# A change to a kernel

A Trainium2 kernel in raw Bass. Each change is traced through the code before it is run; then its result is given, and at the end why.

## The inputs

From the reference program:

~~~python
kernel_name = 'mk_sandwich_d1_jaxref_r4_5beb32'
_drawn_inputs = setup_inputs
def setup_inputs(seed: int=0):
    np.random.seed(seed)
    _w = jnp.asarray
    def _L0_attn_setup():
        import jax, jax.numpy as jnp
        import numpy as np
        B, S, D = (2, 512, 256)
        H, P = (16, 64)
        NUM_OUT = 256
        key = jax.random.key(seed)
        ks = jax.random.split(key, 9)
        sc = 0.05
        return {'x': jax.random.normal(ks[0], (B, S, D), jnp.float32), 'q_w': jax.random.normal(ks[1], (H, P, D), jnp.float32) * sc, 'q_b': jax.random.normal(ks[2], (H, 1, P), jnp.float32) * sc, 'k_w': jax.random.normal(ks[3], (H, P, D), jnp.float32) * sc, 'k_b': jax.random.normal(ks[4], (H, 1, P), jnp.float32) * sc, 'v_w': jax.random.normal(ks[5], (H, P, D), jnp.float32) * sc, 'v_b': jax.random.normal(ks[6], (H, 1, P), jnp.float32) * sc, 'l_w': jax.random.normal(ks[7], (NUM_OUT, P * H), jnp.float32) * sc, 'l_b': jax.random.normal(ks[8], (1, NUM_OUT), jnp.float32) * sc}
    _L0_attn_in = _L0_attn_setup()
    def _L0_ffn_setup():
        import jax, jax.numpy as jnp
        import numpy as np
        DIM = 256
        def _reference_tuple_inner(x, W_r, W_k, W_v, mu_r, mu_k):
            B, T, C = x.shape
            x_prev = jnp.concatenate([jnp.zeros((B, 1, C), x.dtype), x[:, :-1, :]], axis=1)
            xr = mu_r * x + (1.0 - mu_r) * x_prev
            xk = mu_k * x + (1.0 - mu_k) * x_prev
            r = jax.nn.sigmoid(jnp.einsum('btc,dc->btd', xr, W_r))
            k = jnp.einsum('btc,dc->btd', xk, W_k)
            k_act = jnp.square(jax.nn.relu(k))
            out = r * jnp.einsum('btc,dc->btd', k_act, W_v)
            new_state = x[:, -1, :]
            return (out, new_state)
        key = jax.random.key(seed)
        ks = jax.random.split(key, 6)
        B, T, C = (8, 512, DIM)
        x = jax.random.normal(ks[0], (B, T, C), dtype=jnp.float32)
        s = 1.0 / np.sqrt(C)
        W_r = jax.random.uniform(ks[1], (C, C), jnp.float32, -s, s)
        W_k = jax.random.uniform(ks[2], (C, C), jnp.float32, -s, s)
        W_v = jax.random.uniform(ks[3], (C, C), jnp.float32, -s, s)
        mu_r = jax.random.uniform(ks[4], (C,), jnp.float32)
        mu_k = jax.random.uniform(ks[5], (C,), jnp.float32)
        return {'x': x, 'W_r': W_r, 'W_k': W_k, 'W_v': W_v, 'mu_r': mu_r, 'mu_k': mu_k}
    _L0_ffn_in = _L0_ffn_setup()
    _d = {'L0_attn_x': _L0_attn_in['x'], 'L0_attn_q_w': _L0_attn_in['q_w'], 'L0_attn_q_b': _L0_attn_in['q_b'], 'L0_attn_k_w': _L0_attn_in['k_w'], 'L0_attn_k_b': _L0_attn_in['k_b'], 'L0_attn_v_w': _L0_attn_in['v_w'], 'L0_attn_v_b': _L0_attn_in['v_b'], 'L0_attn_l_w': _L0_attn_in['l_w'], 'L0_attn_l_b': _L0_attn_in['l_b'], 'L0_ffn_W_r': _L0_ffn_in['W_r'], 'L0_ffn_W_k': _L0_ffn_in['W_k'], 'L0_ffn_W_v': _L0_ffn_in['W_v'], 'L0_ffn_mu_r': _L0_ffn_in['mu_r'], 'L0_ffn_mu_k': _L0_ffn_in['mu_k']}
    _x0 = _d['L0_attn_x']
    _d['L0_attn_x'] = jax.random.normal(jax.random.fold_in(jax.random.key(seed), 1), (8, 1024, 256), dtype=_x0.dtype)
    del _x0
    return _d
def setup_inputs(seed=0):
    import zlib
    import numpy as np
    out = dict(_drawn_inputs(seed))
    spreads = {}
    factors = {}
    for name, (base, spread) in spreads.items():
        noise = np.random.default_rng([zlib.crc32(name.encode()), seed]).standard_normal(out[name].shape)
        drawn = base * np.exp(spread * noise) if base else spread * noise
        out[name] = jnp.asarray(drawn.astype(out[name].dtype))
    for name, factor in factors.items():
        out[name] = (out[name] * factor).astype(out[name].dtype)
    return out
~~~

## The kernel

This version passes the check below. Parts that the changes do not touch are left out, as marked.

~~~python
from contextlib import ExitStack
import concourse.bass as bass
from concourse import mybir
F32 = mybir.dt.float32
F32R = mybir.dt.float32r
ALU = mybir.AluOpType
ACT = mybir.ActivationFunctionType
AX = mybir.AxisListType
P = 128
HALF = 512
EPS = 1e-5
def attention_ffn_block(nc, x, wqk, bqk, wv, vb, wl, lb, ffn, mu, out, v_scr, c_scr):
    tokens, D = x.shape
    PAIRS = wqk.shape[0] - 1
    HP = PAIRS * P
    Dh = P // 2
    S = 1024
    B = tokens // S
    KT = S // P
    DC = D // P
    SLOTS = B * PAIRS
    assert PAIRS == 8 and KT == 8 and DC == 2 and S == 2 * HALF and B >= 3
    x_tiles = x.rearrange("(n p) d -> n p d", p=P)
# ... lines 24 to 26 left out
    with ExitStack() as ctx:
        def sb(name, shape, dt=F32):
            return ctx.enter_context(nc.sbuf_tensor(name, shape, dt))
        def sem(name):
            return ctx.enter_context(nc.semaphore(name))
# ... lines 32 to 35 left out
        q_st = sb("q_st", [P, 2, 2, S], F32R)
        k_st = sb("k_st", [P, 2, 2, S], F32R)
        k_sw = sb("k_sw", [P, 2, 2, S], F32R)
        e_ring = sb("e_ring", [P, 4, S])
        qk_f = sb("qk_f", [P, 2, HALF])
# ... lines 41 to 46 left out
        c_in = sb("c_in", [P, PAIRS, P])
        c_hi, c_lo = sb("c_hi", [P, PAIRS, P], F32R), sb("c_lo", [P, PAIRS, P], F32R)
# ... lines 49 to 52 left out
        att = sb("att", [P, D])
        x1 = sb("x1", [P, 2, D])
        y_t = sb("y_t", [P, DC, P + 1])
        mix = sb("mix", [P, 2, DC, P])
        mix_hi, mix_lo = sb("mix_hi", [P, 2, DC, P], F32R), sb("mix_lo", [P, 2, DC, P], F32R)
        k_sq = sb("k_sq", [P, DC, P])
        ka_hi, ka_lo = sb("ka_hi", [P, DC, P], F32R), sb("ka_lo", [P, DC, P], F32R)
        gate, ff = sb("gate", [P, D]), sb("ff", [P, D])
        l_bias = sb("l_bias", [P, D])
# ... lines 62 to 68 stand in the diff
        stats = sb("stats", [P, 4, 6])
        mean_var = sb("mean_var", [P, 4, 2])
# ... lines 71 to 75 left out
        score = [ctx.enter_context(nc.psum_tensor(f"score{h}", [P, S], F32)) for h in range(2)]
        context = ctx.enter_context(nc.psum_tensor("context", [P, S], F32))
        side = [ctx.enter_context(nc.psum_tensor(f"side{j}", [P, HALF], F32)) for j in range(2)]
        def sems(names):
            return [sem(n) for n in names.split()]
        bias_dma, wv_dma, wl_dma, ffn_dma, pool_ready, wv_high, wv_split, weights_high, weights_split = sems(
# ... lines 82 to 84 left out
        first_v_dma = sems("first_v_dma0 first_v_dma1")
        first_moments, first_power, first_norm, first_t, first_high, first_low, first_v, first_out = sems(
            "first_moments first_power first_norm first_t first_high first_low first_v first_out")
        scores_done, context_done, xn_transposed, v_done, qk_done = sems(
# ... lines 89 to 98 stand in the diff
        x_in_dma, w_raw_dma, x_res_dma, c_in_dma, v_pair_dma, v_out_dma, q_dma = sems(
            "x_in_dma w_raw_dma x_res_dma c_in_dma v_pair_dma v_out_dma q_dma")
# ... lines 101 to 107 stand in the diff
        AHEAD = {
            "pe": ((context_done, 2), (xn_transposed, 1), (v_done, 2), (qk_done, 4), (att_done, 1),
                   (y_transposed, 1), (ffr_done, 1), (ffv_done, 1)),
            "dve": ((in_step, len(IN)), (post_step, len(POST)), (mix_step, len(MIX)), (tail_step, 2 * len(TAIL))),
# ... lines 112 to 115 left out
        sp_passed, pool_passed, act_passed, dve_passed = sems("sp_passed pool_passed act_passed dve_passed")
        def exp_at(i, kt, h):
            return i * 16 + (kt * 2 + h + 3)
        def context_at(i, kt):
            return i * 8 + (kt + 3)
        def in_at(i, step):
            return i * len(IN) + (IN.index(step) + 1 + len(IN))
        def post_at(n, step):
            return n * len(POST) + (POST.index(step) + 1 + len(POST))
        def mix_at(n, step):
            return n * len(MIX) + (MIX.index(step) + 1 + len(MIX))
        def tail_at(n, step):
            return n * len(TAIL) + (TAIL.index(step) + 1 + 2 * len(TAIL))
        def ff_at(n, step):
            return n * len(FF) + (FF.index(step) + 1)
# ... lines 131 to 136 stand in the diff
        def qk_at(n, u):
            return n * 4 + (u + 5)
# ... lines 139 to 144 left out
        def walk(fori, first_tiles, slot, last_slot):
# ... lines 146 to 158 left out
            first = SLOTS - 8
            with fori(0, 3) as q:
                for par in range(2):
# ... lines 162 to 171 stand in the diff
            return slice(h * Dh, (h + 1) * Dh)
        raw = e_ring[:, :, :].rearrange("p a c -> p (a c)")
        raw_wl = raw[:, 0:2 * S].rearrange("p (g d) -> p g d", d=D)
        raw_ffn = raw[:, 2 * S:2 * S + 3 * DC * D].rearrange("p (w c) -> p w c", w=3)
        raw_x = raw[:, 2 * S:4 * S].rearrange("p (t d) -> p t d", d=D)
        def first_tile(t):
# ... lines 178 to 183 stand in the diff
            for s, n in AHEAD["sp"]:
                sp.sem_inc(s, n)
# ... lines 186 to 215 left out
            def move_k(n, par, c):
                sp.wait_ge(lo_done, lo_at(n, 2 + c))
                sp.sem_inc(sp_passed, 1)
                for dst, src in ((k_st, k_sw), (k_sw, k_st)):
                    sp.dma_start(dst[Dh:P, par, 0, halves(c)].bitcast(F32),
                                 src[0:Dh, par, 0, halves(c)].bitcast(F32)).then_inc(k_dma[c], 16)
# ... lines 222 to 235 stand in the diff
                sp.dma_start(e_ring[:, 0:2, :], wl).then_inc(wl_dma, 16)
                for t in range(KT):
                    sp.wait_ge(first_out, 2 * t + 2)
# ... lines 239 to 247 left out
                move_k(0, 0, 0)
            def slot(s):
                if s.pre:
# ... lines 251 to 259 stand in the diff
                    sp.sem_inc(sp_passed, 1)
                if s.more:
                    load_v(s.i + 1, 1 - s.par)
# ... lines 263 to 271 stand in the diff
            sp.wait_ge(c_out_dma, 16 * (SLOTS + 1))
        @block.gpsimd
        def _(pool):
# ... lines 275 to 278 left out
            pool.memset(not_first[:, :], 1.0)
            pool.memset(ident[:, :], 0.0).then_inc(pool_ready, 1)
# ... lines 281 to 287 stand in the diff
            def power(row, sem_, at, done, n):
                pool.wait_ge(sem_, at)
                pool.sem_inc(pool_passed, 1)
                pool.tensor_tensor(var_eps[:, row:row + 1], mean_var[:, row, 1:2], eps[:, :], ALU.add).then_inc(done, 1)
# ... lines 292 to 295 left out
            def split_w(n):
                pool.wait_ge(w_hi_done, n + 1)
                pool.sem_inc(pool_passed, 1)
                pool.wait_ge(qk_done, qk_at(n - 1, 3))
# ... lines 300 to 309 stand in the diff
                    pool.sem_inc(pool_passed, 1)
                for h, done in enumerate((lo_first, lo_done)):
                    rows = head_rows(h)
# ... lines 313 to 320 left out
            def scale_v(s, kt):
                pool.wait_ge(inv_done, s.i * 8 + (kt + 1))
                pool.sem_inc(pool_passed, 1)
                if kt == 0:
                    pool.wait_ge(v_pair_dma, s.i * 16 + 16)
                    pool.sem_inc(pool_passed, 1)
                pool.tensor_tensor(v_scaled[:, kt % 2, :].rearrange("p (h c) -> p h c", h=2),
                                   v_pair[:, s.par, kt, :].rearrange("p (h c) -> p h c", h=2),
# ... lines 329 to 335 stand in the diff
                low(c_lo[:, :, :], c_in[:, :, :], c_hi[:, :, :]).then_inc(c_lo_done, 1)
            def split_ka(n):
                pool.wait_ge(tail_step, tail_at(n, "high"))
                pool.sem_inc(pool_passed, 1)
                low(ka_lo[:, :, :], k_sq[:, :, :], ka_hi[:, :, :]).then_inc(ka_lo_done, 1)
            def split_mix(n):
                pool.wait_ge(mix_step, mix_at(n, "high"))
                pool.sem_inc(pool_passed, 1)
                low(mix_lo[:, :, :, :], mix[:, :, :, :], mix_hi[:, :, :, :]).then_inc(mix_lo_done, 1)
            def first_tiles():
                for g in range(2):
# ... lines 347 to 351 left out
                    pool.wait_ge(first_power, 2 * g + 1)
# ... lines 353 to 359 stand in the diff
            def power_att(n):
                power(LN_ATT, post_step, post_at(n, "mean"), rstd_att, n)
            def power_x1(n):
                power(LN_X1, post_step, post_at(n, "x1_mean"), rstd_x1, n)
            def power_ff(n):
                power(LN_FF, tail_step, tail_at(n, "mean"), rstd_ff, n)
            def slot(s):
# ... lines 367 to 405 stand in the diff
            for s, n in AHEAD["act"]:
                act.sem_inc(s, n)
            act.wait_ge(bias_dma, 64)
            act.activation(qk_bias[:, 0, :], qk_bias[:, 0, :], ACT.Copy, scale=Dh ** -0.5).then_inc(bias_ready, 1)
            act.wait_ge(bias_ready, 1)
            def high_w(n):
                act.wait_ge(w_raw_dma, n * 16 + 16)
                act.wait_ge(qk_done, qk_at(n - 1, 3))
                act.activation(w_hi[:, :, :], w_raw[:, :, :], ACT.Copy).then_inc(w_hi_done, 1)
            def keep_xt(i, buf, t):
                act.wait_ge(in_step, in_at(i, "low"))
                act.sem_inc(act_passed, 1)
                for dst, src in ((xt_hi, xn_hi), (xt_lo, xn_lo)):
                    last = act.activation(dst[:, buf, :, bass.ts(t, P)], src[:, :, :].bitcast(F32), ACT.Copy)
                last.then_inc(xt_done, 1)
            def full_qk(n, pair, u):
                act.wait_ge(qk_done, qk_at(n, u))
                act.wait_ge(lo_done, lo_at(n, u - 2))
                act.sem_inc(act_passed, 1)
# ... lines 425 to 435 stand in the diff
                    act.wait_ge(context_done, i * 8 + (kt + 1))
# ... lines 437 to 461 stand in the diff
                act.wait_ge(c_out_dma, i * 16 + 16)
                act.activation(c_out[:, :], context[:, :], ACT.Copy).then_inc(c_out_done, 1)
            def store_context(i, b, p):
                act.wait_ge(c_out_done, i + 2)
# ... lines 466 to 470 left out
            def first_tiles():
# ... lines 472 to 474 left out
                for t in range(KT):
                    act.wait_ge(first_t, t + 1)
                    act.activation(xt_hi[:, 0, :, bass.ts(t, P)],
                                   score[t % 2][:, 0:D].rearrange("p (c t) -> p c t", c=DC),
                                   ACT.Copy).then_inc(first_high, 1)
                act.wait_ge(wl_dma, 16)
                act.activation(wl_hi[:, :, :], raw_wl, ACT.Copy).then_inc(weights_high, 1)
# ... lines 482 to 491 stand in the diff
                exps(0, 0)
# ... lines 493 to 529 stand in the diff
        @block.vector
        def _(dve):
            for s, n in AHEAD["dve"]:
                dve.sem_inc(s, n)
            dve.memset(y_t[:, :, :], 0.0)
            def high(out, full):
                return dve.tensor_copy(out, full)
# ... lines 537 to 554 left out
            def in_split(i):
# ... lines 556 to 561 left out
                low(xn_lo[:, :, :], xn, xn_hi[:, :, :]).then_inc(in_step, 1)
            def in_v(i, c):
                dve.wait_ge(v_done, v_at(i, c))
                if c == 0:
# ... lines 566 to 576 stand in the diff
                    dve.reduce_max(neg_max[:, kt % 2, h:h + 1], score[h][:, :], AX.X,
                                   negate=True).then_inc(max_done, 1)
            def inverse(i, kt):
                dve.wait_ge(exp_done, exp_at(i, kt, 1))
                dve.reciprocal(e_inv[:, kt % 2, :], e_sum[:, kt % 2, :]).then_inc(inv_done, 1)
# ... lines 582 to 588 stand in the diff
                dve.tensor_tensor(att[:, :], side[0][:, 0:D], l_bias[:, :], ALU.add).then_inc(post_step, 1)
                moments(LN_ATT, att[:, :], post_step, post_at(n, "bias"), post_at(n, "stats"))
            def post_residual(n, par):
                dve.wait_ge(rstd_att, n * 2 + 2)
                normalise(att[:, :], att[:, :], LN_ATT).then_inc(post_step, 1)
                dve.wait_ge(x_res_dma, n * 16 + 16)
                dve.wait_ge(post_step, post_at(n, "norm"))
                dve.tensor_tensor(x1[:, par, :], att[:, :], x1[:, par, :], ALU.add).then_inc(post_step, 1)
                moments(LN_X1, x1[:, par, :], post_step, post_at(n, "x1"), post_at(n, "x1_stats"))
            def post_y(n, par):
                dve.wait_ge(rstd_x1, n * 2 + 2)
                normalise(att[:, :], x1[:, par, :], LN_X1).then_inc(post_step, 1)
            def post_mix(n):
                dve.wait_ge(y_step, y_at(n, 2))
                dve.wait_ge(ffr_done, n + 1)
                dve.tensor_tensor(mix[:, 1, :, :], y_t[:, :, 1:P + 1], y_t[:, :, 0:P],
                                  ALU.subtract).then_inc(mix_step, 1)
                dve.wait_ge(mix_step, mix_at(n, "diff"))
                for w in range(2):
                    for c in range(DC):
                        last = dve.scalar_tensor_tensor(mix[:, w, c, :], mix[:, 1, c, :], mu_sb[:, w, c:c + 1],
                                                        y_t[:, c, 0:P], ALU.mult, ALU.add)
                last.then_inc(mix_step, 1)
                dve.wait_ge(mix_step, mix_at(n, "mix"))
                high(mix_hi[:, :, :, :], mix[:, :, :, :]).then_inc(mix_step, 1)
            def tail_square(n):
                dve.wait_ge(ff_step, ff_at(n, "relu"))
                dve.tensor_tensor(k_sq[:, :, :], k_sq[:, :, :], k_sq[:, :, :], ALU.mult).then_inc(tail_step, 1)
                dve.wait_ge(tail_step, tail_at(n, "square"))
                dve.wait_ge(ffv_done, n + 1)
                high(ka_hi[:, :, :], k_sq[:, :, :]).then_inc(tail_step, 1)
# ... lines 620 to 630 stand in the diff
                normalise(ff[:, :], ff[:, :], LN_FF).then_inc(tail_step, 1)
                dve.wait_ge(tail_step, tail_at(n, "norm"))
                dve.tensor_tensor(ff[:, :], ff[:, :], x1[:, par, :], ALU.add).then_inc(tail_step, 1)
            def first_tiles():
# ... lines 635 to 655 left out
                for t in range(KT):
# ... lines 657 to 660 left out
                    for c in range(2):
                        dve.wait_ge(first_v, 2 * t + c + 1)
                        dve.tensor_tensor((v_out, c_out)[t % 2][:, halves(c)], first_bank(t, c),
                                          v_bias[:, halves(c)], ALU.add).then_inc(first_out, 1)
                dve.wait_ge(weights_high, 2)
# ... lines 666 to 690 stand in the diff
                        maxima(s.i, kt + 1)
                    elif s.more:
                        maxima(s.i + 1, 0)
# ... lines 694 to 728 stand in the diff
        @block.tensor
# ... lines 730 to 739 stand in the diff
                         for t in ((a_hi, b_hi), (a_hi, b_lo), (a_lo, b_hi))]
                for k, (a, b) in enumerate(terms):
                    mm = pe.matmul(out, a, b, start=first and k == 0, stop=last and k == len(terms) - 1)
                return mm
            def transpose_xn(i):
                take(0, (in_step, in_at(i, "low")))
                pe.wait_ge(in_step, in_at(i, "norm"))
                for c in range(DC):
                    mm = pe.transpose(side[0][:, bass.ts(c, P)], x_n[:, bass.ts(c, P)], ident[:, :])
# ... lines 749 to 755 left out
            def project_qk(n, u):
                take(1, (f_done, f_at(n, u)))
                if u == 0:
                    pe.wait_ge(w_lo_done, n + 2)
                    pe.wait_ge(xt_done, (n // 8) * 8 + 1)
                w = slice((u // 2) * P, (u // 2) * P + P)
                buf = (n // 8) % 2
                split_product(side[1][:, :],
                              [(w_hi[:, k, w], w_lo[:, k, w], xt_hi[:, buf, k, halves(u % 2)],
                                xt_lo[:, buf, k, halves(u % 2)]) for k in range(DC)]).then_inc(qk_done, 1)
# ... lines 766 to 778 left out
            def weighted(i, kt):
# ... lines 780 to 782 left out
                for c in range(2):
                    for h in range(2):
                        mm = pe.matmul(context[head_rows(h), halves(c)], v_scaled[:, kt % 2, head_rows(h)],
                                       e_ring[:, (2 * kt + h) % 4, halves(c)], start=kt == 0, stop=kt == KT - 1)
# ... lines 787 to 823 stand in the diff
                pe.wait_ge(pool_ready, 2)
                def first_transpose(t):
                    pe.wait_ge(first_norm, KT + t + 1)
                    if t >= 2:
                        pe.wait_ge(first_low, t - 1)
                    for c in range(DC):
                        mm = pe.transpose(score[t % 2][:, bass.ts(c, P)], first_tile(t)[:, bass.ts(c, P)], ident[:, :])
# ... lines 831 to 834 left out
                for t in range(KT):
                    pe.wait_ge(first_low, t + 1)
                    for c in range(2):
                        if t >= 2:
                            pe.wait_ge(first_out, 2 * (t - 2) + c + 1)
                        split_product(first_bank(t, c),
                                      [(xt_hi[:, 0, k, bass.ts(t, P)], xt_lo[:, 0, k, bass.ts(t, P)],
                                        wv_hi[:, k, halves(c)], wv_lo[:, k, halves(c)])
# ... lines 843 to 895 stand in the diff
    import concourse.bacc as bacc
# ... lines 897 to 899 left out
    B, S, D = x.shape
    H, Dh, _ = f["attn_q_w"].shape
# ... lines 902 to 928 left out
~~~

## The check

Each version is built for the chip and then run in the instruction-level simulator with its race detector on. The run must end, and the outputs must be finite and agree with the reference within bounds. A version can fail by a data race, a semaphore race, a deadlock, NaN or inf, wrong values, a read of memory that it has not written, or a refusal by the build. The simulator fills memory that was never written with NaN and refuses most reads of bytes that still belong to an earlier tile. The race detector takes semaphore waits and drains, with what follows from them, as order. Queue order serves between TensorE's matmuls and transposes, except in the row-tile case below; on another engine it does not order a compute instruction's write after an earlier compute instruction's read, whatever the distance. It also counts as data races, when nothing orders them, two engines on one PSUM bank and 32-partition quadrant, reads included; two matmuls from different row tiles of one tiling mode into one bank and quadrant; and two Pool instructions in which different Q7 cores both read or both write the same 16 partitions, the cores being counted from each operand's start partition. A wait on an engine's compute instruction covers its earlier compute instructions. Most reads of SBUF or PSUM bytes last written under another tensor's name are refused, padding included.

## Change 1, to the kernel above

~~~diff
--- before.py
+++ after.py
@@ -62,7 +62,7 @@
         ident = sb("ident", [P, P])
         qk_bias = sb("qk_bias", [P, 2, PAIRS + 1])
         mu_sb = sb("mu_sb", [P, 2, DC])
-        not_first = sb("not_first", [P, KT])
+        not_first = sb("not_first", [P, KT + 1])
         neg_half = sb("neg_half", [P, 1])
         neg_max = sb("neg_max", [P, 2, 2])
         e_sum, e_inv = sb("e_sum", [P, 2, 2]), sb("e_inv", [P, 2, 2])
@@ -89,10 +89,10 @@
             "scores_done context_done xn_transposed v_done qk_done")
         att_done, y_transposed, ffk_done, ffr_done, ffv_done = sems(
             "att_done y_transposed ffk_done ffr_done ffv_done")
-        max_done, inv_done, in_step, q_hi_done, post_step, mix_step, tail_step = sems(
-            "max_done inv_done in_step q_hi_done post_step mix_step tail_step")
-        exp_done, f_done, k_hi_done, w_hi_done, xt_done, y_step, ff_step, c_out_done = sems(
-            "exp_done f_done k_hi_done w_hi_done xt_done y_step ff_step c_out_done")
+        max_done, inv_done, in_step, c_hi_done, post_step, mix_step, tail_step = sems(
+            "max_done inv_done in_step c_hi_done post_step mix_step tail_step")
+        exp_done, f_done, hi_done, w_hi_done, xt_done, y_step, ff_step, c_out_done = sems(
+            "exp_done f_done hi_done w_hi_done xt_done y_step ff_step c_out_done")
         v_scaled_done, lo_first, lo_done, w_lo_done, c_lo_done, ka_lo_done, mix_lo_done = sems(
             "v_scaled_done lo_first lo_done w_lo_done c_lo_done ka_lo_done mix_lo_done")
         rstd_in, rstd_att, rstd_x1, rstd_ff = sems("rstd_in rstd_att rstd_x1 rstd_ff")
@@ -101,7 +101,7 @@
         k_dma = sems("k_dma0 k_dma1")
         c_out_dma, out_dma = sems("c_out_dma out_dma")
         IN = "stats mean norm high low v0 v1".split()
-        POST = "high bias stats mean norm x1 x1_stats x1_mean y".split()
+        POST = "bias stats mean norm x1 x1_stats x1_mean y".split()
         MIX = "diff mix high".split()
         TAIL = "square high gate product stats mean norm out".split()
         FF = "relu exp sum".split()
@@ -131,6 +131,8 @@
         def y_at(n, step):
             return n * 2 + step
         def f_at(n, u):
+            return n * 4 + (u + 1)
+        def hi_at(n, u):
             return n * 4 + (u + 1)
         def lo_at(n, u):
             return n * 4 + (u + 3)
@@ -162,10 +164,13 @@
                     slot(Slot(q * 2 + (first + par), B - 1, q * 2 + par, par, pre=False))
             slot(Slot(first + 6, B - 1, 6, 0, pre=False))
             slot(Slot(first + 7, B - 1, 7, 1, pre=False, qk=False, more=False))
-            with fori(0, KT // 2) as q:
+            last_slot(first, first - 1, None, 1)
+            with fori(0, 3) as q:
                 for par in range(2):
-                    last_slot(q * 2 + (first + par), q * 2 + (first + par - 1), par)
-            last_slot(None, SLOTS - 1, 0)
+                    last_slot(q * 2 + (first + 1 + par), q * 2 + (first + par), q * 2 + (first - 1 + par), par)
+            last_slot(first + 7, first + 6, first + 5, 0)
+            last_slot(None, SLOTS - 1, SLOTS - 2, 1)
+            last_slot(None, None, SLOTS - 1, 0)
         def halves(c):
             return slice(c * HALF, (c + 1) * HALF)
         def head_rows(h):
@@ -178,6 +183,9 @@
             return raw_x[:, t, :]
         def first_bank(t, c):
             return side[1 - c][:, :] if t % 2 else context[:, halves(c)]
+        SIDE0, SIDE1, LAST_K, LAST_R, LAST_Y = range(5)
+        banks = [side[0][:, :], side[1][:, :], context[:, 0:HALF], context[:, HALF:S], score[0][:, 0:HALF]]
+        OUT_PARTS = ((0, 2), (2, 5), (5, 8))
         block = ctx.enter_context(nc.Block())
         @block.sync
         def _(sp):
@@ -222,14 +230,14 @@
                     sp.dma_start(dst[0:Dh, par, 1, halves(c)].bitcast(F32),
                                  src[Dh:P, par, 1, halves(c)].bitcast(F32)).then_inc(k_dma[c], 16)
             def load_post(n, par, stored):
-                sp.wait_ge(tail_step, tail_at(n - 2, "out"))
-                sp.sem_inc(sp_passed, 1)
-                sp.dma_start(x1[:, par, :], x_tiles[n]).then_inc(x_res_dma, 16)
                 sp.wait_ge(c_lo_done, n + 1)
                 sp.sem_inc(sp_passed, 1)
                 sp.wait_ge(c_out_dma, stored)
                 sp.sem_inc(sp_passed, 1)
                 sp.dma_start(c_in[:, :, :], c_scr_tiles[n]).then_inc(c_in_dma, 16)
+                sp.wait_ge(tail_step, tail_at(n - 2, "out"))
+                sp.sem_inc(sp_passed, 1)
+                sp.dma_start(x1[:, par, :], x_tiles[n]).then_inc(x_res_dma, 16)
             def first_tiles():
                 load_w(0, 0)
                 sp.wait_ge(wv_split, 1)
@@ -251,9 +259,9 @@
                     load_x(s.i)
                 if s.qk:
                     load_w(s.i + 1, s.p + 1)
-                move_k(s.i, s.par, 1)
                 if s.post:
                     load_post(s.i - 8, s.par, s.b * 128 + 16)
+                move_k(s.i, s.par, 1)
                 if s.pre:
                     store_v(s.i, s.b + 1, s.p)
                     sp.wait_ge(v_out_dma, s.i * 16 + 32)
@@ -263,9 +271,9 @@
                 if s.qk:
                     move_q(s.i + 1, 1 - s.par)
                     move_k(s.i + 1, 1 - s.par, 0)
-            def last_slot(n, o, par):
+            def last_slot(n, a, o, par):
                 if n is not None:
-                    load_post(n, par, 16 * SLOTS + 16)
+                    load_post(n, 1 - par, 16 * SLOTS + 16)
             walk(sp.Fori, first_tiles, slot, last_slot)
             sp.wait_ge(out_dma, 16 * (SLOTS + 1))
             sp.wait_ge(v_out_dma, 16 * (SLOTS - 7))
@@ -281,7 +289,7 @@
             pool.wait_ge(pool_ready, 1)
             pool.affine_select(out=ident[:, :], in_=ident[:, :], compare_op=ALU.not_equal, fill=1.0, base=0,
                                pattern=[[-1, P]], channel_multiplier=1)
-            pool.memset(not_first[:, 0:1], 0.0).then_inc(pool_ready, 1)
+            pool.memset(not_first[:, 1:2], 0.0).then_inc(pool_ready, 1)
             pool.wait_ge(pool_ready, 2)
             def low(out, full, high):
                 return pool.tensor_tensor(out, full, high.bitcast(F32), ALU.subtract)
@@ -300,10 +308,7 @@
                 pool.sem_inc(pool_passed, 1)
                 low(w_lo[:, :, :], w_raw[:, :, :], w_hi[:, :, :]).then_inc(w_lo_done, 1)
             def split_qk(n, par, u):
-                if u < 2:
-                    pool.wait_ge(q_hi_done, n * 2 + (u + 1))
-                else:
-                    pool.wait_ge(k_hi_done, n * 2 + (u - 1))
+                pool.wait_ge(hi_done, hi_at(n, u))
                 pool.sem_inc(pool_passed, 1)
                 if u == 0:
                     pool.wait_ge(q_dma, n * 32 + 32)
@@ -329,7 +334,7 @@
                                    e_inv[:, kt % 2, :].unsqueeze(2).broadcast_to([P, 2, Dh]),
                                    ALU.mult).then_inc(v_scaled_done, 1)
             def split_context(n):
-                pool.wait_ge(post_step, post_at(n, "high"))
+                pool.wait_ge(c_hi_done, n + 1)
                 pool.sem_inc(pool_passed, 1)
                 pool.wait_ge(att_done, n + 1)
                 pool.sem_inc(pool_passed, 1)
@@ -353,7 +358,7 @@
                     pool.tensor_tensor(first_rstd[:, tiles], first_eps[:, tiles], neg_half[:, :].broadcast_to([P, 4]),
                                        ALU.pow).then_inc(first_power, 1)
                 split_w(0)
-                for u in range(4):
+                for u in range(3):
                     split_qk(0, 0, u)
             def power_in(i):
                 power(LN_IN, in_step, in_at(i, "mean"), rstd_in, i)
@@ -367,39 +372,39 @@
                 n, o = s.i - 8, s.i - 9
                 for kt in range(KT):
                     scale_v(s, kt)
+                    if kt == 0 and s.tail:
+                        power_att(o)
                     if kt == 0 and s.pre:
                         power_in(s.i)
                     if kt == 0 and s.tail:
-                        split_mix(o)
+                        power_x1(o)
+                    if kt == 1:
+                        split_qk(s.i, s.par, 3)
                     if kt == 1 and s.qk:
                         split_w(s.i + 1)
-                    if kt == 2 and s.tail:
-                        split_ka(o)
                     if kt == 2 and s.post:
                         split_context(n)
-                    if kt == 5 and s.post:
-                        power_att(n)
+                    if kt == 3 and s.tail:
+                        split_mix(o)
+                    if kt == 5 and s.tail:
+                        split_ka(o)
                     if 3 <= kt <= 5 and s.qk:
                         split_qk(s.i + 1, 1 - s.par, kt - 3)
-                    if kt == 5 and s.post:
-                        power_x1(n)
                     if kt == 6 and s.tail:
                         power_ff(o)
-                    if kt == 7 and s.qk:
-                        split_qk(s.i + 1, 1 - s.par, 3)
-            def last_slot(n, o, par):
+            def last_slot(n, a, o, par):
+                if a is not None:
+                    power_att(a)
+                if o is not None:
+                    split_ka(o)
+                if a is not None:
+                    power_x1(a)
                 if n is not None:
                     split_context(n)
                 if o is not None:
-                    split_mix(o)
-                if n is not None:
-                    power_att(n)
-                if o is not None:
-                    split_ka(o)
-                if n is not None:
-                    power_x1(n)
-                if o is not None:
                     power_ff(o)
+                if a is not None:
+                    split_mix(a)
             walk(pool.Fori, first_tiles, slot, last_slot)
         @block.scalar
         def _(act):
@@ -425,11 +430,12 @@
                 act.activation(qk_f[:, u % 2, :], side[1][:, :], ACT.Identity,
                                bias=qk_bias[:, u // 2, bass.ds(pair, 1)],
                                scale=Dh ** -0.5 if u < 2 else 1.0).then_inc(f_done, 1)
-            def high_k(n, par, c):
-                act.wait_ge(f_done, f_at(n, 2 + c))
+            def high_qk(n, par, u):
+                act.wait_ge(f_done, f_at(n, u))
                 for h in range(2):
-                    last = act.activation(k_st[head_rows(h), par, h, halves(c)], qk_f[head_rows(h), c, :], ACT.Copy)
-                last.then_inc(k_hi_done, 1)
+                    last = act.activation((q_st, k_st)[u // 2][head_rows(h), par, h, halves(u % 2)],
+                                          qk_f[head_rows(h), u % 2, :], ACT.Copy)
+                last.then_inc(hi_done, 1)
             def exps(i, kt):
                 for h in range(2):
                     act.wait_ge(max_done, i * 16 + (kt * 2 + h + 1))
@@ -437,25 +443,25 @@
                     act.activation(e_ring[:, (2 * kt + h) % 4, :], score[h][:, :], ACT.Exp,
                                    bias=neg_max[:, kt % 2, h:h + 1],
                                    accum_out=e_sum[:, kt % 2, h:h + 1]).then_inc(exp_done, 1)
-            def ff_relu(n):
+            def ff_relu(n, bank):
                 act.wait_ge(ffk_done, n + 1)
                 act.wait_ge(ka_lo_done, n + 1)
-                act.activation(k_sq[:, :, :], side[1][:, 0:D].rearrange("p (c t) -> p c t", c=DC),
+                act.activation(k_sq[:, :, :], banks[bank][:, 0:D].rearrange("p (c t) -> p c t", c=DC),
                                ACT.Relu).then_inc(ff_step, 1)
-            def ff_gate(n):
+            def ff_gate(n, bank):
                 act.wait_ge(ffr_done, n + 2)
                 act.wait_ge(tail_step, tail_at(n - 1, "product"))
-                act.activation(gate[:, :], side[0][:, 0:D], ACT.Exp, scale=-1.0).then_inc(ff_step, 1)
+                act.activation(gate[:, :], banks[bank][:, 0:D], ACT.Exp, scale=-1.0).then_inc(ff_step, 1)
                 act.wait_ge(ff_step, ff_at(n, "exp"))
                 act.activation(gate[:, :], gate[:, :], ACT.Copy, bias=1.0).then_inc(ff_step, 1)
-            def keep_y(n, t):
+            def keep_y(n, t, bank):
                 act.wait_ge(mix_step, mix_at(n - 1, "mix"))
                 act.sem_inc(act_passed, 1)
                 act.activation(y_t[:, :, 0:1], y_t[:, :, P:P + 1], ACT.Copy,
                                scale=not_first[:, bass.ds(t, 1)]).then_inc(y_step, 1)
                 act.wait_ge(y_transposed, n + 2)
                 act.wait_ge(y_step, y_at(n, 1))
-                act.activation(y_t[:, :, 1:P + 1], side[1][:, 0:D].rearrange("p (c t) -> p c t", c=DC),
+                act.activation(y_t[:, :, 1:P + 1], banks[bank][:, 0:D].rearrange("p (c t) -> p c t", c=DC),
                                ACT.Copy).then_inc(y_step, 1)
             def keep_context(i):
                 act.wait_ge(context_done, context_at(i, 7))
@@ -482,10 +488,9 @@
                 act.wait_ge(ffn_dma, 16)
                 act.activation(ffn_hi[:, :, :, :].rearrange("p w c d -> p w (c d)"), raw_ffn,
                                ACT.Copy).then_inc(weights_high, 1)
-                for u in range(4):
+                for u in range(3):
                     full_qk(0, 0, u)
-                    if u >= 2:
-                        high_k(0, 0, u - 2)
+                    high_qk(0, 0, u)
                 act.wait_ge(weights_split, 1)
                 for d in first_v_dma:
                     act.wait_ge(d, 16 * KT // 2)
@@ -493,37 +498,36 @@
             def slot(s):
                 n, o = s.i - 8, s.i - 9
                 for kt in range(KT):
-                    if kt == 0 and s.qk:
-                        high_w(s.i + 1)
+                    if kt == 1:
+                        full_qk(s.i, s.p, 3)
+                        high_qk(s.i, s.par, 3)
                     if kt == 2 and s.tail:
-                        ff_gate(o)
-                    if kt == 2 and s.pre:
-                        keep_xt(s.i, (s.b + 1) % 2, s.p)
+                        keep_y(o, s.p, SIDE0)
+                    if kt == 4 and s.tail:
+                        ff_relu(o, SIDE0)
+                    if kt == 5 and s.tail:
+                        ff_gate(o, SIDE0)
                     if 3 <= kt <= 5 and s.qk:
                         full_qk(s.i + 1, s.p + 1, kt - 3)
-                    if kt == 5 and s.qk:
-                        high_k(s.i + 1, 1 - s.par, 0)
-                    if kt == 7 and s.qk:
-                        full_qk(s.i + 1, s.p + 1, 3)
-                        high_k(s.i + 1, 1 - s.par, 1)
-                    if kt == 7 and s.post:
-                        keep_y(n, s.p)
+                        high_qk(s.i + 1, 1 - s.par, kt - 3)
                     if kt < KT - 1:
                         exps(s.i, kt + 1)
                     elif s.more:
                         exps(s.i + 1, 0)
-                    if kt == 1 and s.tail:
-                        ff_relu(o)
+                    if kt == 1 and s.pre:
+                        keep_xt(s.i, (s.b + 1) % 2, s.p)
+                    if kt == 1 and s.qk:
+                        high_w(s.i + 1)
                 keep_context(s.i)
                 store_context(s.i, s.b, s.p)
                 if s.tail:
                     store_out(o)
-            def last_slot(n, o, par):
+            def last_slot(n, a, o, par):
                 if o is not None:
-                    ff_relu(o)
-                    ff_gate(o)
-                if n is not None:
-                    keep_y(n, n - (SLOTS - 8))
+                    ff_relu(o, LAST_K)
+                    ff_gate(o, LAST_R)
+                if a is not None:
+                    keep_y(a, a - (SLOTS - 9), LAST_Y)
                 if o is not None:
                     store_out(o)
             walk(act.Fori, first_tiles, slot, last_slot)
@@ -566,11 +570,6 @@
                     dve.wait_ge(v_out_dma, i * 16 + 16)
                 dve.tensor_tensor(v_out[:, halves(c)], side[1 - c][:, :], v_bias[:, halves(c)],
                                   ALU.add).then_inc(in_step, 1)
-            def high_q(n, par, u):
-                dve.wait_ge(f_done, f_at(n, u))
-                for h in range(2):
-                    last = high(q_st[head_rows(h), par, h, halves(u)], qk_f[head_rows(h), u, :])
-                last.then_inc(q_hi_done, 1)
             def maxima(i, kt):
                 for h in range(2):
                     dve.wait_ge(scores_done, i * 16 + (kt * 2 + h + 1))
@@ -582,7 +581,7 @@
             def post_high_context(n):
                 dve.wait_ge(c_in_dma, n * 16 + 16)
                 dve.wait_ge(att_done, n + 1)
-                high(c_hi[:, :, :], c_in[:, :, :]).then_inc(post_step, 1)
+                high(c_hi[:, :, :], c_in[:, :, :]).then_inc(c_hi_done, 1)
             def post_attention(n):
                 dve.wait_ge(att_done, n + 2)
                 dve.wait_ge(y_transposed, n + 1)
@@ -620,11 +619,11 @@
             def tail_gate(n):
                 dve.wait_ge(ff_step, ff_at(n, "sum"))
                 dve.reciprocal(gate[:, :], gate[:, :]).then_inc(tail_step, 1)
-            def tail_product(n):
+            def tail_product(n, bank):
                 dve.wait_ge(ffv_done, n + 2)
                 dve.wait_ge(out_dma, n * 16 + 16)
                 dve.wait_ge(tail_step, tail_at(n, "gate"))
-                dve.tensor_tensor(ff[:, :], side[0][:, 0:D], gate[:, :], ALU.mult).then_inc(tail_step, 1)
+                dve.tensor_tensor(ff[:, :], banks[bank][:, 0:D], gate[:, :], ALU.mult).then_inc(tail_step, 1)
                 moments(LN_FF, ff[:, :], tail_step, tail_at(n, "product"), tail_at(n, "stats"))
             def tail_out(n, par):
                 dve.wait_ge(rstd_ff, n * 2 + 2)
@@ -666,25 +665,27 @@
                 low(wl_lo[:, :, :], raw_wl, wl_hi[:, :, :])
                 low(ffn_lo[:, :, :, :].rearrange("p w c d -> p w (c d)"), raw_ffn,
                     ffn_hi[:, :, :, :].rearrange("p w c d -> p w (c d)")).then_inc(weights_split, 1)
-                for u in range(2):
-                    high_q(0, 0, u)
                 maxima(0, 0)
             def slot(s):
                 n, o = s.i - 8, s.i - 9
                 for kt in range(KT):
                     inverse(s.i, kt)
+                    if kt == 0 and s.tail:
+                        post_attention(o)
                     if kt == 0 and s.pre:
                         in_moments(s.i)
                     if kt == 1 and s.pre:
                         in_split(s.i)
+                    if kt == 1 and s.tail:
+                        post_y(o, 1 - s.par)
                     if kt == 2 and s.pre:
                         in_v(s.i, 0)
+                    if kt == 2 and s.post:
+                        post_high_context(n)
                     if kt == 3 and s.pre:
                         in_v(s.i, 1)
-                    if kt == 5 and s.post:
-                        post_attention(n)
-                    if kt == 6 and s.post:
-                        post_y(n, s.par)
+                    if kt == 6 and s.tail:
+                        tail_product(o, SIDE1)
                     if kt == 7 and s.tail:
                         tail_out(o, 1 - s.par)
                     if kt < KT - 1:
@@ -694,35 +695,30 @@
                     if kt == 0 and s.pre:
                         in_norm(s.i)
                     if kt == 0 and s.tail:
+                        post_residual(o, 1 - s.par)
+                    if kt == 2 and s.tail:
                         post_mix(o)
-                    if kt == 1 and s.tail:
+                    if kt == 4 and s.tail:
                         tail_square(o)
-                    if kt == 2 and s.post:
-                        post_high_context(n)
-                    if kt == 3 and s.tail:
+                    if kt == 5 and s.tail:
                         tail_gate(o)
-                    if 3 <= kt <= 4 and s.qk:
-                        high_q(s.i + 1, 1 - s.par, kt - 3)
-                    if kt == 5 and s.post:
-                        post_residual(n, s.par)
-                    if kt == 6 and s.tail:
-                        tail_product(o)
-            def last_slot(n, o, par):
+            def last_slot(n, a, o, par):
+                if a is not None:
+                    post_attention(a)
+                if o is not None:
+                    tail_square(o)
+                if a is not None:
+                    post_residual(a, par)
                 if n is not None:
                     post_high_context(n)
                 if o is not None:
-                    post_mix(o)
-                if n is not None:
-                    post_attention(n)
+                    tail_gate(o)
+                if a is not None:
+                    post_y(a, par)
                 if o is not None:
-                    tail_square(o)
-                    tail_gate(o)
-                if n is not None:
-                    post_residual(n, par)
-                if o is not None:
-                    tail_product(o)
-                if n is not None:
-                    post_y(n, par)
+                    tail_product(o, SIDE1)
+                if a is not None:
+                    post_mix(a)
                 if o is not None:
                     tail_out(o, 1 - par)
             walk(dve.Fori, first_tiles, slot, last_slot)
@@ -730,10 +726,10 @@
         def _(pe):
             for s, n in AHEAD["pe"]:
                 pe.sem_inc(s, n)
-            busy = [[], []]
+            busy = [[] for _ in banks]
             def take(bank, *freed):
-                for s, at in busy[bank]:
-                    pe.wait_ge(s, at)
+                for done, at in busy[bank]:
+                    pe.wait_ge(done, at)
                 busy[bank] = list(freed)
             def split_product(out, pairs, first=True, last=True):
                 terms = [t for a_hi, a_lo, b_hi, b_lo in pairs
@@ -787,37 +783,36 @@
                 mm.then_inc(context_done, 1)
             def project_out(n, part):
                 if part == 0:
-                    take(0, (post_step, post_at(n, "bias")))
+                    take(SIDE0, (post_step, post_at(n, "bias")))
                     pe.wait_ge(c_lo_done, n + 2)
                 mm = split_product(side[0][:, 0:D],
                                    [(c_hi[:, g, :], c_lo[:, g, :], wl_hi[:, g, :], wl_lo[:, g, :])
-                                    for g in range(part * PAIRS // 2, (part + 1) * PAIRS // 2)],
-                                   first=part == 0, last=part == 1)
-                if part == 1:
+                                    for g in range(*OUT_PARTS[part])], first=part == 0, last=part == 2)
+                if part == 2:
                     mm.then_inc(att_done, 1)
-            def transpose_y(n):
-                take(1, (y_step, y_at(n, 2)))
+            def transpose_y(n, bank):
+                take(bank, (y_step, y_at(n, 2)))
                 pe.wait_ge(post_step, post_at(n, "y"))
                 for c in range(DC):
-                    mm = pe.transpose(side[1][:, bass.ts(c, P)], att[:, bass.ts(c, P)], ident[:, :])
+                    mm = pe.transpose(banks[bank][:, bass.ts(c, P)], att[:, bass.ts(c, P)], ident[:, :])
                 mm.then_inc(y_transposed, 1)
-            def feed_k(n):
-                take(1, (ff_step, ff_at(n, "relu")))
+            def feed_k(n, bank):
+                take(bank, (ff_step, ff_at(n, "relu")))
                 pe.wait_ge(mix_lo_done, n + 1)
                 for d in range(DC):
-                    mm = split_product(side[1][:, bass.ts(d, P)],
+                    mm = split_product(banks[bank][:, bass.ts(d, P)],
                                        [(ffn_hi[:, 1, c, bass.ts(d, P)], ffn_lo[:, 1, c, bass.ts(d, P)],
                                          mix_hi[:, 1, c, :], mix_lo[:, 1, c, :]) for c in range(DC)])
                 mm.then_inc(ffk_done, 1)
-            def feed_r(n):
-                take(0, (ff_step, ff_at(n, "exp")))
-                split_product(side[0][:, 0:D],
+            def feed_r(n, bank):
+                take(bank, (ff_step, ff_at(n, "exp")))
+                split_product(banks[bank][:, 0:D],
                               [(mix_hi[:, 0, c, :], mix_lo[:, 0, c, :], ffn_hi[:, 0, c, :], ffn_lo[:, 0, c, :])
                                for c in range(DC)]).then_inc(ffr_done, 1)
-            def feed_v(n):
-                take(0, (tail_step, tail_at(n, "product")))
+            def feed_v(n, bank):
+                take(bank, (tail_step, tail_at(n, "product")))
                 pe.wait_ge(ka_lo_done, n + 2)
-                split_product(side[0][:, 0:D],
+                split_product(banks[bank][:, 0:D],
                               [(ka_hi[:, c, :], ka_lo[:, c, :], ffn_hi[:, 2, c, :], ffn_lo[:, 2, c, :])
                                for c in range(DC)]).then_inc(ffv_done, 1)
             def first_tiles():
@@ -843,53 +838,56 @@
                                        for k in range(DC)]).then_inc(first_v, 1)
                     if t + 2 < KT:
                         first_transpose(t + 2)
-                busy[:] = [[], [(first_out, 2 * KT)]]
-                for u in range(4):
+                busy[SIDE1] = [(first_out, 2 * KT)]
+                for u in range(3):
                     project_qk(0, u)
                 pe.wait_ge(first_out, 2 * KT)
                 scores(0, 0, 0)
             def slot(s):
                 n, o = s.i - 8, s.i - 9
-                busy[0] = ([(tail_step, tail_at(o - 1, "product")), (post_step, post_at(n - 1, "bias"))] if s.tail
-                           else [(in_step, in_at(s.i - 1, "v1"))])
-                busy[1] = [(y_step, y_at(n - 1, 2))] if s.tail else [(f_done, f_at(s.i, 3))]
-                if s.tail:
-                    busy[1].append((f_done, f_at(s.i, 3)))
+                busy[SIDE0] = [(post_step, post_at(o, "bias")) if s.tail else (in_step, in_at(s.i - 1, "v1"))]
+                busy[SIDE1] = [(tail_step, tail_at(o - 1, "product")), (f_done, f_at(s.i, 2))][not s.tail:]
                 for kt in range(KT):
                     if kt < KT - 1:
                         scores(s.i, s.par, kt + 1)
                     elif s.more:
                         scores(s.i + 1, 1 - s.par, 0)
                     weighted(s.i, kt)
+                    if kt == 0:
+                        project_qk(s.i, 3)
                     if kt == 0 and s.pre:
                         transpose_xn(s.i)
-                    if kt == 1 and s.tail:
-                        feed_k(o)
-                        feed_r(o)
                     if kt == 1 and s.pre:
                         project_v(s.i, 0)
+                    if kt == 1 and s.tail:
+                        transpose_y(o, SIDE0)
                     if kt == 2 and s.pre:
                         project_v(s.i, 1)
                     if 2 <= kt <= 4 and s.qk:
                         project_qk(s.i + 1, kt - 2)
-                    if 3 <= kt <= 4 and s.post:
-                        project_out(n, kt - 3)
+                    if kt == 3 and s.tail:
+                        feed_k(o, SIDE0)
+                    if kt == 4 and s.tail:
+                        feed_r(o, SIDE0)
                     if kt == 5 and s.tail:
-                        feed_v(o)
-                    if kt == 6 and s.qk:
-                        project_qk(s.i + 1, 3)
-                    if kt == 6 and s.post:
-                        transpose_y(n)
-            def last_slot(n, o, par):
-                busy[:] = [[(tail_step, tail_at(o - 1, "product"))], [(y_step, y_at(o, 2))]]
+                        feed_v(o, SIDE1)
+                    if kt >= 5 and s.post:
+                        project_out(n, kt - 5)
+            def last_slot(n, a, o, par):
+                if o is not None:
+                    busy[SIDE1] = [(tail_step, tail_at(o - 1, "product"))]
+                    busy[LAST_K] = [(ff_step, ff_at(o - 1, "relu")), (c_out_done, SLOTS + 1)]
+                    busy[LAST_R] = [(ff_step, ff_at(o - 1, "exp")), (c_out_done, SLOTS + 1)]
+                    feed_k(o, LAST_K)
+                    feed_r(o, LAST_R)
+                    feed_v(o, SIDE1)
+                if a is not None:
+                    busy[LAST_Y] = [(y_step, y_at(a - 1, 2)), (exp_done, exp_at(SLOTS - 1, KT - 1, 1))]
+                    transpose_y(a, LAST_Y)
                 if n is not None:
-                    project_out(n, 0)
-                    project_out(n, 1)
-                feed_k(o)
-                feed_r(o)
-                feed_v(o)
-                if n is not None:
-                    transpose_y(n)
+                    busy[SIDE0] = [(post_step, post_at(a, "bias"))]
+                    for part in range(3):
+                        project_out(n, part)
             walk(pe.Fori, first_tiles, slot, last_slot)
 def kernel(**inputs):
     import numpy as np
~~~

### Trace

1. Hunks, in order.
- `not_first` grows to 9 columns; its zero moves to column 1.
- Semaphores: `q_hi_done`, `k_hi_done` become `hi_done`; `c_hi_done` is new; `POST` loses "high".
- `last_slot(n, a, o, par)`: ten calls, three tiles in flight.
- `banks`: `side0`, `side1`, both banks of `context`, one of `score[0]`; `OUT_PARTS`.
- SP: `load_post` issues `c_in` before `x1`, and stands before `move_k(…, 1)`.
- Pool, ACT, DVE, PE: unit 3 of q/k moves into its own slot. Everything of a tile after `project_out` moves to slot n + 9.
- ACT makes the q high parts; `keep_xt` and `high_w` move.

2. `not_first`. Slot i runs `keep_y(o, s.p, SIDE0)` with o = i − 9. Slot 9 has p = 1 and o = 0: column 1 is 0, right. Slot 16 has p = 0 and tile 7: column 0 is 1. In the last part the index is `a - (SLOTS - 9)`, from 0 for a = SLOTS−9 to 8 for a = SLOTS−1, inside 9 columns. `memset` of all columns comes before any use.

3. Walk. Slot SLOTS−1 projects n = SLOTS−9 and finishes o = SLOTS−10. The first extra call takes n = first, a = first−1, no o. The loop gives n = first+1 to first+6, then first+7, then two drain calls. No tile is skipped. Parities: call 1 has par 1, so `load_post(first, 0)` and `post_residual(first-1, 1)`; loop par 0 gives n odd into half 1, a even from half 0, `tail_out(o, 1)` for o odd. All match n % 2.

4. Unit 3. PE runs `project_qk(s.i, 3)` at kt 0, Pool splits it at kt 1, SP then moves it with `lo_at(n, 3)` = 4n + 6. The printed order keeps units 3, then 0 to 2 of i+1, so `qk_done`, `f_done`, `hi_done`, `lo_done` count in order. `high_w(i+1)` waits `qk_at(i, 3)` = 4i + 8, which PE reaches at kt 0. `qk_f[1]` is reused after `lo_at(n, u-2)`. The second half of k serves key tiles 4 to 7 if the per-half `k_dma` is used so; the lines of `scores` are left out.

5. PE banks in a slot. SIDE1: unit 3, `project_v(…,0)`, units 0 to 2, `feed_v`. The next slot opens with `tail_at(o - 1, "product")` and `f_at(s.i, 2)`, both last readers; without a tail the slice `[not s.tail:]` keeps only the second. SIDE0 opens with `post_at(o, "bias")`, reader of the previous slot's `project_out`. Then `transpose_xn`, `transpose_y`, `project_v(…,1)`, `feed_k`, `feed_r`, `project_out` each pass through `take`. In the last part, the context banks wait `c_out_done` SLOTS+1 and `score[0]` waits the last exp, which itself followed the maximum. These close.

6. Can a slot deadlock? Slot i, kt 0: `post_attention(o)`, `power_att`, `in_moments`, `power_in`, `in_norm`, `post_residual`, `power_x1` run in matching order on DVE and Pool. kt 1: `in_split`, then `post_y`; PE's `transpose_y` waits on both. kt 2: `keep_y`, then `post_mix`. kt 3: `split_mix`, `feed_k`. kt 4: `ff_relu`, `tail_square`, `feed_r`. kt 5: `ff_gate`, `split_ka`, `feed_v`. kt 6: product, `power_ff`. kt 7: out. Every wait points back. In an extra call, DVE `post_high_context(n)` needs `c_in`, which SP now issues before it waits for `tail_at(n - 2, "out")`; the swap avoids a cycle there.

7. The `c_in` buffer. `load_post(n+1)` waits `c_lo_done` n+2, so the split of n is over. That split followed `c_hi_done`, and that followed the wait on `c_in_dma`. At most one `c_in` load is in flight, and its semaphore is clean.

8. The `x1` load and `x_res_dma`. Load n is issued in slot n+8. Its only printed waiter is `dve.wait_ge(x_res_dma, n * 16 + 16)` in `post_residual(n)`. That call stood at kt 5 of slot n+8; it is now at kt 0 of slot n+9. Load n+1 waits `c_lo_done` n+2, `c_out_dma` and `tail_at(n - 1, "out")`. The last is done by DVE at kt 7 of slot n+8.
 - Before: kt 7's `tail_out` followed kt 5's wait on load n, so load n was known complete when load n+1 started.
 - After: DVE reaches "out" of tile n−1 before it waits on load n at all.

9. Does another wait order the two loads? With n = 0: load 0 in slot 8, waited by DVE at slot 9 kt 0 for 16. Load 1 goes out in slot 9 after "out" of tile −1 (satisfied from the start by the AHEAD counts), `c_lo_done` 2 and the stored contexts. `c_lo_done` 2 leads back to `c_in_dma`, not `x_res_dma`. The context stores come from ACT and earlier slots. Of SP's printed work between them, `move_k(8, …, 1)`, `store_v` and the moves for tile 9 wait on PE, Pool and DVE work of slot 8, none of which waits on `x_res_dma`; `sp.wait_ge(v_out_dma, s.i * 16 + 32)` waits for SP's own v store. The insides of `load_x` and `load_w` are left out, but they need slot-8 progress for tile 9's x and weights.
 A middle case is no better: n = 4, wait for 80, load 5 out after "out" of tile 3, slot 12 kt 7.

10. Could queue order save it? Both loads come from SP. The Trainium skill's page on DMA says completion is not FIFO per issuing engine, that a DMA posts its 16 as separate engine completions, and that with two DMAs in flight on one semaphore the wait for the first can pass on increments of the second. It asks for one semaphore per in-flight slot. The two x1 halves differ, so the buffers do not clash; the one semaphore may. If both loads are in flight together, the value 16n + 16 can be met by a mix of both, leaving part of x1 of tile n unlanded when DVE adds it.

11. The last part repeats it: load first is issued after "out" of first−2, while the wait on load first−1 is only in the first extra call.

12. Weighing. Banks, parities, indices and the slot order hold. The missing order between the DVE wait on x1 load n and the increments of load n+1 exists for every tile from slot 9 on, independent of timing. A data race on x1 would be its consequence; the semaphore itself is what is met first. What stays open is whether hidden SP waits order the loads. The forecast is a semaphore race on `x_res_dma`.

Verdict before the run: it fails with a semaphore race (chance of passing: 22 in 100).

### Result

The version passed the check.

## Why change 1 passed

A near version deadlocked:

~~~text
DeadlockException: Deadlock detected!
simulate(): machine quiescent with 9 timeline(s) still parked — deadlock:
  Core 0: DVE waits for SP, SP waits for DVE.
  The program has branches, so an instruction said to be still to come may never run.
  Core 0: DVE is stuck at I-7574 (EventSemaphore, just before kernel.py:540): c_in_dma (Sem161) is 912 and must be >= 928. SP I-996 (DMACopy, kernel.py:240) would add 16, but comes 7 instructions after I-978, where SP is stuck; 2 more instructions would add to it.
[cut]
~~~

From that version to this one:

~~~diff
--- before.py
+++ after.py
@@ -231,7 +231,4 @@
                                  src[Dh:P, par, 1, halves(c)].bitcast(F32)).then_inc(k_dma[c], 16)
             def load_post(n, par, stored):
-                sp.wait_ge(tail_step, tail_at(n - 2, "out"))
-                sp.sem_inc(sp_passed, 1)
-                sp.dma_start(x1[:, par, :], x_tiles[n]).then_inc(x_res_dma, 16)
                 sp.wait_ge(c_lo_done, n + 1)
                 sp.sem_inc(sp_passed, 1)
@@ -239,4 +236,7 @@
                 sp.sem_inc(sp_passed, 1)
                 sp.dma_start(c_in[:, :, :], c_scr_tiles[n]).then_inc(c_in_dma, 16)
+                sp.wait_ge(tail_step, tail_at(n - 2, "out"))
+                sp.sem_inc(sp_passed, 1)
+                sp.dma_start(x1[:, par, :], x_tiles[n]).then_inc(x_res_dma, 16)
             def first_tiles():
                 load_w(0, 0)
~~~

The tightest place is the part after the last slot. There, one DVE call runs `post_high_context(n)` and only later `tail_out(o, 1 - par)`, with o = n − 2. In `load_post`, SP now issues `sp.dma_start(c_in[:, :, :], c_scr_tiles[n])` before `sp.wait_ge(tail_step, tail_at(n - 2, "out"))`. DVE therefore gets `c_in` without SP first needing the "out" that ends the same DVE call.

The near version has the two reversed. Its message has DVE wait for `c_in_dma` to reach 928 = 16·57 + 16, so n = 57. With SLOTS = 64 and first = 56, that is the first trip of the new loop: a = 56, o = 55. SP's I-978 is likely the wait for "out" of tile 55, which DVE reaches only after `post_high_context(57)`. The copy I-996, which would add the 16, comes behind it.

In the slots, and in the first extra call, "out" of n − 2 belongs to the slot before, so the old order closed no cycle there.

The rule comes from the code and the message: a wait must not stand ahead of the work on which its own increment depends. The delayed x1 load is safe, since `post_residual(n)` reads it only in the next call.

The trace in hindsight. Steps 8 to 12 took `x_res_dma` for a likely checker failure. Their count for the slots holds in one part: no printed wait puts DVE's wait on load n before load n + 1 starts. What was assumed is that the checker reports this, although both loads come from SP's queue and each adds 16; the run reports nothing. Whether an unseen wait orders load n + 1 after DVE's wait or its increments are ordered after those of load n is not shown; either would do. Step 12 even named the first of these, yet forecast 22.

Step 11, "The last part repeats it", is too wide, and so is step 12's "for every tile from slot 9 on". In the last part the order of DVE's wait on load n before load n + 1 is missing only in the first extra call. From load first + 1 on, `tail_at(n - 2, "out")` comes from a DVE call that has already run `post_residual(a, par)` with a = n − 1, so the two loads are ordered.

That a shared semaphore can be met by a mix of two loads when both are in flight follows the Trainium skill's DMA page. Step 6 had the real point, the swap, in one sentence.

To carry over. When a software pipeline gains a stage, write out for its drain calls which tile each wait names, and check that a load's producer does not wait for a step that its consumer reaches only after that load. Where a consumer's wait moves a slot later, also check whether two loads on its semaphore can now be in flight.
